# A change to a kernel

A Trainium2 kernel in Tile for eight cores. Each change is traced through the code before it is run; then its result is given, and at the end why.

## The inputs

From the reference program:

~~~python
kernel_name = 'mk_xattn_ffn_d1_seqx_r4_061976'
~~~

The reference program's inputs, by name, type and shape, before any split over the cores:

~~~text
x: bfloat16 [8, 256, 512]
ctx_2048: bfloat16 [8, 256, 512]
L0_xattn_Wq: bfloat16 [512, 512]
L0_xattn_Wk: bfloat16 [128, 512]
L0_xattn_Wv: bfloat16 [128, 512]
L0_xattn_Wfc: bfloat16 [512, 512]
L0_xattn_bfc: bfloat16 [512]
L0_ffn_gate_weight: bfloat16 [8, 512]
L0_ffn_gate_w: bfloat16 [8, 352, 512]
L0_ffn_up_w: bfloat16 [8, 352, 512]
L0_ffn_down_w: bfloat16 [8, 512, 352]
L0_ffn_sh_gate_w: bfloat16 [704, 512]
L0_ffn_sh_up_w: bfloat16 [704, 512]
L0_ffn_sh_down_w: bfloat16 [512, 704]
~~~

## The kernel

This version passes the check below. Parts that the changes do not touch are left out, as marked.

~~~python
from contextlib import ExitStack
import concourse.bass as bass
import concourse.tile as tile
from concourse import mybir
from concourse.libnrt import PhysicalAddress, get_dma_mask_from_physical, logical_to_physical_core_id
from concourse.masks import make_identity
from concourse.kernels.custom_comms.operand import DstId, remote_transfer
BF = mybir.dt.bfloat16
F32 = mybir.dt.float32
ALU = mybir.AluOpType
ACT = mybir.ActivationFunctionType
AX = mybir.AxisListType
ENG = mybir.EngineType
GROUPS = [list(range(8))]
ALL = ("core_a", "core_b", "hbm")
P = 128
FC = [(0, 128), (128, 128), (256, 96)]
OVER = 1e34
VMAX = 1e3
SHIFT = 180.0
NK = 32
LIMIT = 64
PIECES = [(0, 1, 4, 0, 2), (1, 4, 8, 0, 1), (2, 4, 8, 1, 2)]
def input_shard_spec():
    return {
        "x": (ALL, None, None),
        "ctx_2048": (ALL, None, None),
        "L0_ffn_gate_w": (ALL, None, None),
        "L0_ffn_up_w": (ALL, None, None),
        "L0_ffn_down_w": (ALL, None, None),
        "L0_ffn_sh_gate_w": ("hbm", ("core_a", "core_b")),
        "L0_ffn_sh_up_w": ("hbm", ("core_a", "core_b")),
        "L0_ffn_sh_down_w": (("core_a", "core_b"), "hbm"),
    }
def _mask(arm, r):
    first = arm.logical - arm.logical % 8
    src, dst = (logical_to_physical_core_id(first + i, arm.node_id_4, trn_type="TRN2") for i in (r, 0))
    return src, dst, get_dma_mask_from_physical(src, dst)
def kernel(tc: tile.TileContext, ins: dict, outs: list) -> None:
# ... lines 40 to 42 left out
    V, S, G, T = nc.vector, nc.scalar, nc.gpsimd, nc.tensor
    ORDERED = {ENG.PE, ENG.DVE, ENG.Activation}
    with ExitStack() as es:
# ... lines 46 to 51 left out
        xs = big.tile([P, 2, 512], BF, name="xs")
        cs = st0.tile([P, 2, 512], BF, name="cs")
        wk = st0.tile([P, 512], BF, name="wk")
        wq = st0.tile([P, 4, 512], BF, name="wq")
        rx = big.tile([P, 8192], BF, name="rx")
# ... lines 57 to 61 left out
        sgu = stage.tile([P, 2, 3, 128], BF, name="sgu")
# ... lines 63 to 65 left out
        bfc = stage.tile([1, 512], BF, name="bfc")
        rw = stage.tile([8, 512], BF, name="rw")
# ... lines 68 to 73 left out
        nc.sync.dma_start(out=wv, in_=ins["L0_xattn_Wv"][:, :])
        for w, nm in enumerate(("L0_ffn_sh_gate_w", "L0_ffn_sh_up_w")):
            nc.sync.dma_start(out=sgu[:, w, 0:2, :], in_=ins[nm][0:256, :].rearrange("(a p) d -> p a d", p=P))
            nc.sync.dma_start(out=sgu[:96, w, 2, :], in_=ins[nm][256:352, :])
# ... lines 78 to 87 left out
        dummy = st0.tile([P, 512], BF, name="dummy")
        identt = big.tile([P, P], BF, name="ident")
        ident = identt[:]
        Kp = big.tile([P, 8, 256], BF, name="Kp")
        KB = big.tile([P, 8, 4, NK], BF, name="KB")
        Qaug = big.tile([P, 2, 32, 32], BF, name="Qaug")
        selK = st0.tile([P, 8, 4, 32], BF, name="selK")
        shA = stage.tile([P, 1088], BF, name="shA")
        exA = [stage.tile([P, 8 * fn + 512], BF, name=f"exA{j}") for j, (f0, fn) in enumerate(FC)]
        V1 = big.tile([P, 2, 8, 17], BF, name="V1")
        nhalf = big.tile([P, 1], F32, name="nhalf")
        biasK = big.tile([P, 1], F32, name="biasK")
        V.memset(dummy[:], 0.0)
        G.memset(shA[:, 960:1088].bitcast(F32), 0.0)
        make_identity(nc, ident)
        G.memset(nhalf[:], -0.5)
        G.memset(selK[:].rearrange("p a b c -> p (a b c)").bitcast(F32), 0.0)
        G.memset(Qaug[:].rearrange("p a b c -> p (a b c)").bitcast(F32), 0.0)
        G.memset(Qaug[:, :, :, 17], SHIFT)
        G.memset(V1[:], 1.0)
        G.memset(exA[2][:, 768:1280].bitcast(F32), 0.0)
        ln, stats_done = {}, [False, False]
        def ln_stats(src, t, name):
            st = work.tile([P, 6], F32, name=name + "st")
            mv = work.tile([P, 2], F32, name=name + "mv")
            ve = work.tile([P, 1], F32, name=name + "ve")
            rs = work.tile([P, 1], F32, name=name + "rs")
            ln[name, t] = (mv, rs)
            V.bn_stats(out=st[:], in_=src)
            yield
            V.bn_aggr(out=mv[:], in_=st[:])
            yield
            V.tensor_scalar_add(ve[:], mv[:, 1:2], 1e-5)
            G.tensor_tensor(out=rs[:], in0=ve[:], in1=nhalf[:], op=ALU.pow)
        def evac(o, i, eng, scale=None):
            if eng == "v":
                if scale is None:
                    V.tensor_copy(o, i)
                else:
                    V.tensor_scalar_mul(o, i, scale)
            elif eng == "g":
                G.tensor_copy(o, i)
            elif scale is None:
                S.copy(o, i)
            else:
                S.mul(o, i, scale)
        xn = st0.tile([P, 2, 512], BF, name="xn")
        xnT = st0.tile([P, 4, 256], BF, name="xnT")
        cT = stage.tile([P, 4, 256], BF, name="cT")
        wkT = st0.tile([P, 4, P], BF, name="wkT")
        wvT = stage.tile([P, 4, P], BF, name="wvT")
        wqT = st0.tile([P, 4, 512], BF, name="wqT")
        kT = st0.tile([P, 256], BF, name="kT")
        wfcT = big.tile([P, 4, 512], BF, name="wfcT")
        rwT = big.tile([P, 4, 8], BF, name="rwT")
        a_sh = big.tile([P, 8, 1088], BF, name="a_sh")
        a_ex = [big.tile([P, 8, 8 * fn + 512], BF, name=f"a_ex{j}") for j, (f0, fn) in enumerate(FC)]
        QM0 = big.tile([P, 2, 8, 128], BF, name="QM0")
        cc_cm = tc.collective(replica_groups=GROUPS, sems=4,
                              shared_outs=[a_sh[:], a_ex[0][:], a_ex[1][:], a_ex[2][:]])
        cc = cc_cm.__enter__()
        sems = cc.sems
        arrivals = []
        def arrive():
            sem, inc, dst = arrivals.pop(0)
            cc.wait_inc(sem, inc, acquire=[dst])
        def bcast(i, dst, src):
            inc = cc.remote_dma_broadcast_einops(dst, src, remote_sem=sems[i], repeat="R p f -> S p R f")
            arrivals.append((sems[i], inc, dst))
        def tr4(pool, src, dst, n_in=P, n_out=P, eng="v", scale=None, name="pf"):
            pt = pool.tile([P, 4, 128], BF, name=name)
            for k in range(4):
                T.transpose(pt[:n_out, k, 0:n_in], src(k), identt[:n_in, 0:n_in])
            yield
            evac(dst, pt[:n_out, :, 0:n_in], eng, scale)
        def run(g):
            for _ in g:
                pass
        def rows(w, *idx):
            return lambda k: w[idx + (slice(k * 128, (k + 1) * 128),)]
        def qtr(pool, t, c0, n, dst, name="pf", eng="v"):
            pt = pool.tile([P, 4, 128], BF, name=name)
            for c in range(n):
                T.transpose(pt[:, c, :], Qaug[:, t, 4 * (c0 + c):4 * (c0 + c) + 4, :].rearrange("p h s -> p (h s)"), ident)
            yield
            evac(dst, pt[:, 0:n, :], eng)
        SC = {"v": "v", "a": "a", "g": "v"}
        def f_sgu(pool, g):
            pt = pool.tile([P, 2, 352], BF, name="pf")
            for w in range(2):
                for j, (f0, fn) in enumerate(FC):
                    T.transpose(pt[:, w, f0:f0 + fn], sgu[:fn, w, j, :], identt[:fn, 0:fn])
            yield
            evac(shA[:, 0:704].rearrange("p (w f) -> p w f", w=2), pt[:], g)
        def f_sd(pool, g):
            pt = pool.tile([P, 3, 128], BF, name="pf")
            for j, (f0, fn) in enumerate(FC):
                T.transpose(pt[:fn, j, :], sd[:, f0:f0 + fn], ident)
            yield
            evac(shA[:, 704:960].rearrange("p (a d) -> p a d", a=2), pt[:, 0:2, :], "a", 0.5)
            evac(shA[:96, 960:1088], pt[:96, 2, :], "a", 0.5)
            bcast(0, a_sh[:], shA[:])
# ... lines 190 to 194 left out
        def pj(shape):
            npj[0] += 1
            return psT.tile(shape, F32, name=f"st{npj[0] % 4}")
        def kproj(i, eng):
            kp2 = pj([P, 2, 256])
            for j in range(2):
                T.matmul(kp2[:, j, :], selK[:, 2 * i + j, :, :].rearrange("p r s -> p (r s)"), kT[:], start=True, stop=True)
            yield
            if eng == "v":
                V.tensor_scalar_add(Kp[:, 2 * i:2 * i + 2, :], kp2[:], biasK[:])
            else:
                S.activation(Kp[:, 2 * i:2 * i + 2, :], kp2[:], ACT.Identity, bias=biasK[:])
        def kdiag(c):
            for r in range(4):
                sl = slice(32 * r, 32 * r + 17)
                V.tensor_copy(KB[sl, c:c + 4, r, :], Kp[sl, c:c + 4, 0:NK])
        def qproj(t, eng, tile_):
            for k in range(4):
                T.matmul(tile_[:], xnT[:, k, t * 128:(t + 1) * 128], wqT[:, k, :], start=(k == 0), stop=(k == 3))
            yield
            evac(Qaug[:, t, :, 0:16], tile_[:].rearrange("p (h d) -> p h d", d=16), eng)
        def f_xnT(pool, t, g):
            return tr4(pool, rows(xn, slice(None), t), xnT[:, :, t * 128:(t + 1) * 128], eng=g, name="pf")
        def f_norm(t):
            V.tensor_scalar(xn[:, t, :], xs[:, t, :], ln["ln1", t][0][:, 0:1], ln["ln1", t][1][:], ALU.subtract, ALU.mult)
        def f_v(pool, t):
            vps = pool.tile([P, 512], F32, name="pf")
            for k in range(4):
                T.matmul(vps[:, 0:128], cT[:, k, t * 128:(t + 1) * 128], wvT[:, k, :], start=(k == 0), stop=(k == 3))
            yield
            evac(V1[:, t, :, 0:16], vps[:, 0:128].rearrange("p (g d) -> p g d", g=8), "v")
        fills = [lambda p, g: tr4(p, rows(wv, slice(None)), wvT[:], eng=g, name="pf"),
                 lambda p, g: f_v(p, 0), lambda p, g: f_v(p, 1),
                 ]
        def f_gate(pool, j, fn, w, off, g):
            v = exA[j][:, 0:8 * fn].rearrange("p (k w f) -> p k w f", k=4, w=2)
            return tr4(pool, lambda k: w[:fn, j, k * 128:(k + 1) * 128], v[:, :, off, :], n_in=fn, eng=g, name="pf")
        def f_down(pool, j, f0, fn, g):
            yield from tr4(pool, lambda k: dw[:, k, f0:f0 + fn],
                           exA[j][:fn, 8 * fn:8 * fn + 512].rearrange("p (k f) -> p k f", k=4), n_out=fn, eng=SC[g], scale=0.5, name="pf")
            bcast(1 + j, a_ex[j][:], exA[j][:])
        for j, (f0, fn) in enumerate(FC):
            fills += [lambda p, g, j=j, fn=fn: f_gate(p, j, fn, gw, 0, g), lambda p, g, j=j, fn=fn: f_gate(p, j, fn, uw, 1, g),
                      lambda p, g, j=j, f0=f0, fn=fn: f_down(p, j, f0, fn, g)]
        def f_bfcT(pool, g):
            pt = pool.tile([P, 512], F32, name="pf")
            for k in range(4):
                T.matmul(pt[:, k:k + 1], bfc[0:1, k * 128:(k + 1) * 128], onesm[0:1, 0:1], start=True, stop=True)
            yield
            evac(bfcT[:], pt[:, 0:4], "v")
        def f_wg(pool, g):
            pt = pool.tile([P, 512], F32, name="pf")
            ptv = pt[:, 0:32].rearrange("p (i e) -> p i e", i=4)
            for i in range(4):
                for a in range(4):
                    T.matmul(ptv[:, i, :], wfc[:, a, i * 128:(i + 1) * 128], rwT[:, a, :], start=(a == 0), stop=(a == 3))
            yield
            V.tensor_copy(wg32[:], ptv)
            V.tensor_copy(wg[:, 0], wg32[:])
            V.tensor_tensor(out=wg[:, 1], in0=wg32[:], in1=wg[:, 0], op=ALU.subtract)
        def f_L0(pool, g):
            pt = pool.tile([P, 512], F32, name="pf")
            for k in range(4):
                T.matmul(pt[:, 16:24], onesm[:], rwT[:, k, :], start=(k == 0), stop=(k == 3))
            for t in range(2):
                for k in range(4):
                    T.matmul(pt[:, 8 * t:8 * t + 8], xsT[:, k, t * 128:(t + 1) * 128], rwT[:, k, :], start=(k == 0), stop=False)
                for k in range(4):
                    T.matmul(pt[:, 8 * t:8 * t + 8], bfcT[:, k:k + 1].to_broadcast([P, P]), rwT[:, k, :], start=False, stop=(k == 3))
            yield
            V.tensor_copy(L0[:], pt[:, 0:16].rearrange("p (t e) -> p t e", t=2))
            V.tensor_scalar_mul(nsg[:], pt[:, 16:24], -1.0)
        fills += [lambda p, g, a=a: tr4(p, rows(wfc, slice(None), a), wfcT[:, :, a * 128:(a + 1) * 128], eng=g, name="pf") for a in range(4)]
        fills += [lambda p, g: tr4(p, rows(rw, slice(None)), rwT[:], n_in=8, eng=g, name="pf"), f_bfcT,
                  lambda p, g: tr4(p, rows(xs, slice(None), 0), xsT[:, :, 0:128], eng=g, name="pf"),
                  lambda p, g: tr4(p, rows(xs, slice(None), 1), xsT[:, :, 128:256], eng=g, name="pf"), f_wg, f_L0]
        def chain_a(t, pool, name, eng):
            ta = tr4(pool, rows(att, slice(None), t), attT[:, :, t * 128:(t + 1) * 128], eng=eng, name=name)
            next(ta)
            yield "x"
            run(ta)
            yield "x"
            pp = pool.tile([P, 512], F32, name=name)
            for k in range(4):
                T.matmul(pp[:], attT[:, k, t * 128:(t + 1) * 128], wfcT[:, k, :], start=(k == 0), stop=(k == 3))
            lg = pool.tile([P, 512], F32, name=name)
            for k in range(4):
                for p in range(2):
                    T.matmul(lg[:, 0:8], attT[:, k, t * 128:(t + 1) * 128], wg[:, p, k, :],
                             start=(k == 0 and p == 0), stop=(k == 3 and p == 1))
            yield "x"
            V.tensor_tensor(out=x1[:, t, :], in0=pp[:], in1=xb[:, t, :], op=ALU.add)
            z1 = work.tile([P, 8], F32, name="z1")
            V.tensor_tensor(out=z1[:], in0=lg[:, 0:8], in1=L0[:, t, :], op=ALU.add)
            yield
            yield from ln_stats(x1[:, t, :], t, "ln2")
            stats_done[t] = True
            mv, rs = ln["ln2", t]
            z = work.tile([P, 8], F32, name="z")
            ln["z", t] = z
            V.scalar_tensor_tensor(out=z[:], in0=nsg[:], scalar=mv[:, 0:1], in1=z1[:], op0=ALU.mult, op1=ALU.add)
        def chain_pre(t, pool, name, e0, e1):
            yield from chain_a(t, pool, name, e0)
            yield "x"
            yield "x"
            make_h(t, V)
            cb = chain_b(t)
            next(cb)
            yield "x"
            yield "x"
            th = tr4(pool, rows(h, slice(None), t), hT[:, :, t * 128:(t + 1) * 128], eng=e1, name=name)
            next(th)
            yield "x"
            run(th)
            overflow(t)
            yield from cb
        def chain_post(t, pool, name, e1):
            r = rank(t, pool, name)
            next(r)
            yield "x"
            onehot(t, next(r))
            yield "x"
            for k in range(4):
                g = gather(t, k, pool, name, e1[k])
                next(g)
                yield "x"
                run(g)
            yield "x"
            ts = slotsT(t, pool, name, "v")
            next(ts)
            yield "x"
            run(ts)
        def make_h(t, eng):
            mv, rs = ln["ln2", t]
            eng.tensor_scalar(h[:, t, :], x1[:, t, :], mv[:, 0:1], rs[:], ALU.subtract, ALU.mult)
        def chain_b(t):
            mv, rs = ln["ln2", t]
            z = ln["z", t]
            V.tensor_reduce(out=gsb[:, t, 0:4], in_=z[:].rearrange("p (g e) -> p g e", e=2), op=ALU.max, axis=AX.X)
            yield
            g8 = work.tile([P, 8], F32, name="g8")
            V.max(out=g8[:], in_=gsb[:, t, :])
            yield
            pen = work.tile([P, 4], F32, name="pen")
            V.tensor_scalar(pen[:], gsb[:, t, 0:4], g8[:, 1:2], -1e30, ALU.is_lt, ALU.mult)
            le = work.tile([P, 8], F32, name="le")
            V.tensor_scalar(le[:], z[:], g8[:, 0:1], rs[:], ALU.subtract, ALU.mult)
            ex = work.tile([P, 8], F32, name="ex")
            sm = work.tile([P, 1], F32, name="sm")
            S.activation(ex[:], le[:], ACT.Exp, accum_out=sm[:])
            yield
            me = work.tile([P, 8], F32, name="me")
            V.tensor_tensor(out=me[:].rearrange("p (g e) -> p g e", e=2), in0=z[:].rearrange("p (g e) -> p g e", e=2),
                            in1=pen[:].unsqueeze(2).to_broadcast([P, 4, 2]), op=ALU.add)
            yield
            M = work.tile([P, 8], F32, name="Ma")
            for i in range(2):
                m8 = work.tile([P, 8], F32, name=f"m8{i}")
                V.max(out=m8[:], in_=me[:])
                yield
                ix = work.tile([P, 8], mybir.dt.uint32, name=f"ix{i}")
                V.max_index(out=ix[:], in_max=m8[:], in_values=me[:])
                yield
                ixf = work.tile([P, 1], F32, name=f"ixf{i}")
                V.tensor_copy(ixf[:], ix[:, 0:1])
                yield
                if i == 0:
                    V.tensor_scalar(M[:], iota8[:], ixf[:], None, ALU.is_equal)
                    rsm = work.tile([P, 1], F32, name="rsm")
                    V.reciprocal(rsm[:], sm[:])
                    yield
                    me2 = work.tile([P, 8], F32, name="me2")
                    V.scalar_tensor_tensor(out=me2[:], in0=M[:], scalar=-2e30, in1=me[:], op0=ALU.mult, op1=ALU.add)
                    me = me2
                    yield
                else:
                    V.scalar_tensor_tensor(out=Mb[:, t, :], in0=iota8[:], scalar=ixf[:], in1=M[:], op0=ALU.is_equal, op1=ALU.add)
                    yield
            V.scalar_tensor_tensor(out=wt[:, t, :], in0=ex[:], scalar=rsm[:], in1=Mb[:, t, :], op0=ALU.mult, op1=ALU.mult)
        def rank(t, pool, name):
            rk = pool.tile([P, 512], F32, name=name)
            T.matmul(rk[:, 0:8], ltri[:], Mb[:, t, :], start=True, stop=True)
            T.matmul(rk[:, 8:16], onesm[:], Mb[:, t, :], start=True, stop=True)
            T.matmul(rk[:, 16:19], onesm[:], over[:, t, :], start=True, stop=True)
            yield
            rp = work.tile([P, 8], BF, name="rp")
            V.scalar_tensor_tensor(out=rp[:], in0=rk[:, 0:8], scalar=1.0, in1=Mb[:, t, :], op0=ALU.add, op1=ALU.mult)
            V.tensor_scalar(cnt[:, t, 0:8], rk[:, 8:16], 1.0, 64.0, ALU.max, ALU.min)
            V.tensor_reduce(out=cnt[:, t, 8:9], in_=rk[:, 8:19], op=ALU.max, axis=AX.X)
            yield rp
        def overflow(t):
            V.tensor_copy(smx[:, t, 2:3], vmx[:])
            V.tensor_scalar(over[:, t, :], smx[:, t, :], OVER, 256.0, ALU.is_gt, ALU.mult)
        def onehot(t, rp):
            V.tensor_tensor(out=oh[:, t], in0=iota1[:, 0:64].unsqueeze(1).to_broadcast([P, 8, 64]),
                            in1=rp[:].unsqueeze(2).to_broadcast([P, 8, 64]), op=ALU.is_equal)
            G.tensor_tensor(out=ohw[:, t], in0=oh[:, t], in1=wt[:, t, :].unsqueeze(2).to_broadcast([P, 8, 64]), op=ALU.mult)
        def gather(t, k, pool, name, eng):
            pg = pool.tile([P, 512], F32, name=name)
            T.matmul(pg[:], h[:, t, k * 128:(k + 1) * 128], oh[:, t].rearrange("p e s -> p (e s)"), start=True, stop=True)
            yield
            evac(hs[t][:, k, :], pg[:], eng)
        def slotsT(t, pool, name, eng):
            ohf = ohw[:, t].rearrange("p e s -> p (e s)")
            return tr4(pool, lambda k: ohf[:, k * 128:(k + 1) * 128], ohT[:, t], eng=eng, name=name)
        Es, ovs, QM1 = {}, {}, {}
        def stA(i):
            t, c = divmod(2 * i, 8)
            sp = psF.tile([P, 2, 4, NK], F32, name="pf")
            for j in range(2):
                T.matmul(sp[:, j], QM0[:, t, c + j, :], KB[:, c + j], start=True, stop=True)
            V.reduce_max(out=Qaug[:, t, 4 * c:4 * c + 8, 16], in_=sp[:].rearrange("p j r k -> p (j r) k"), axis=AX.X)
        def stB(i):
            t, c = divmod(2 * i, 8)
            QM1[i] = work.tile([P, 2, 128], BF, name="QM1", bufs=3)
            return qtr(psF, t, c, 2, QM1[i][:])
        def stC(i):
            t, c = divmod(2 * i, 8)
            sts = [psT.tile([P, 2, 2, 128], F32, name=f"st{r}") for r in range(4)]
            for j in range(2):
                for kt in range(2):
                    for r in range(4):
                        sl = slice(32 * r, 32 * r + 32)
                        T.matmul(sts[r][:, j, kt, :], Kp[sl, c + j, kt * 128:(kt + 1) * 128], QM1[i][sl, j, :],
                                 start=True, stop=True)
            for r in range(4):
                E = sEp.tile([P, 2, 2, 128], BF, name="E")
                S.activation(E[:], sts[r][:], ACT.Exp, scale=0.25)
                Es[i, r] = E
        def stD(i):
            t, c = divmod(2 * i, 8)
            if c % 4 == 0:
                ovs[i // 2] = psO.tile([P, 16, 17], F32, name="ov")
            ov = ovs[i // 2]
            for r in range(4):
                E = Es.pop((i, r))
# ... lines 431 to 434 left out
            if c % 4 == 2:
                rc = work.tile([P, 16], F32, name="rc")
                V.reciprocal(rc[:], ov[:, :, 16])
                V.tensor_reduce(out=smx[:, t, c // 4:c // 4 + 1], in_=ov[:, :, 16], op=ALU.max, axis=AX.X)
                V.tensor_tensor(out=att[:, t, (c // 4) * 256:(c // 4) * 256 + 256].rearrange("p (h d) -> p h d", d=16),
                                in0=ov[:, :, 0:16], in1=rc[:].unsqueeze(2).to_broadcast([P, 16, 16]), op=ALU.mult)
        def f_vmx(pool, g):
            V.tensor_reduce(out=vmx[:], in_=V1[:].rearrange("p a b c -> p (a b c)"), op=ALU.max, axis=AX.X, apply_absolute_value=True)
            V.tensor_scalar_mul(vmx[:], vmx[:], OVER / VMAX)
            yield
        c0 = chain_pre(0, psF, "pf", "v", "a")
        wvT_, v0_, v1_, *ex, w0, w1, w2, w3, rw_, bf_, xs0, xs1, wg_, l0_ = fills
        q1_ = lambda p, g: qproj(1, g, p.tile([P, 512], F32, name="pf"))
        qm_ = [lambda p, g, i=i: qtr(p, 1, 4 * i, 4, QM0[:, 1, 4 * i:4 * i + 4, :], eng=g) for i in range(2)]
        fills = [wvT_, v0_, v1_, lambda p, g: f_xnT(p, 1, g),
                 q1_, ex[0], ex[1], qm_[0],
# ... lines 451 to 454 left out
        def fill(engs):
            for g in engs:
                if fills:
                    run(fills.pop(0)(psF, g))
        def adv(nd=3):
            for _ in range(nd):
                if next(c0, "x") == "x":
                    return
        FILL = ["vvvv", "vvvv", "vvvv", "vvvvv", "vvvvv", "vvv", "vv", "", ""]
        def step(i):
            def more():
                if i >= LATE:
                    adv()
# ... lines 468 to 485 left out
        LATE = 5
        with tc.manual_schedule(engines=ORDERED):
            pd = psO.tile([P, 512], F32, name="ov")
# ... lines 489 to 553 left out
            stA(1)
        with tc.manual_schedule(engines={ENG.PE, ENG.Pool}):
            step(0)
            step(1)
        st0_cm.__exit__(None, None, None)
        mid = es.enter_context(tc.sbuf_pool(name="mid", bufs=1))
        sA = es.enter_context(tc.sbuf_pool(name="sA", bufs=2))
        onesm = mid.tile([P, P], BF, name="onesm")
        ltri = mid.tile([P, P], BF, name="ltri")
        iotai = mid.tile([P, P], mybir.dt.int32, name="iotai")
        iota1 = mid.tile([P, P], BF, name="iota1")
        iota8 = mid.tile([P, 8], F32, name="iota8")
        gsb = mid.tile([P, 2, 8], F32, name="gsb")
        att = mid.tile([P, 2, 512], BF, name="att")
        attT = mid.tile([P, 4, 256], BF, name="attT")
        xsT = mid.tile([P, 4, 256], BF, name="xsT")
        xb = mid.tile([P, 2, 512], F32, name="xb")
        x1 = mid.tile([P, 2, 512], F32, name="x1")
        h = mid.tile([P, 2, 512], BF, name="h")
        hT = mid.tile([P, 4, 256], BF, name="hT")
        oh = mid.tile([P, 2, 8, 64], BF, name="oh")
        ohw = mid.tile([P, 2, 8, 64], BF, name="ohw")
        ohT = mid.tile([P, 2, 4, P], BF, name="ohT")
        hs = [mid.tile([P, 4, 512], BF, name=f"hs{t}") for t in range(2)]
        wg = mid.tile([P, 2, 4, 8], BF, name="wg")
        wg32 = mid.tile([P, 4, 8], F32, name="wg32")
        bfcT = mid.tile([P, 4], BF, name="bfcT")
        L0 = mid.tile([P, 2, 8], F32, name="L0")
        nsg = mid.tile([P, 8], F32, name="nsg")
        wt = mid.tile([P, 2, 8], BF, name="wt")
        Mb = mid.tile([P, 2, 8], BF, name="Mb")
        cnt = mid.tile([P, 2, 9], mybir.dt.int32, name="cnt")
        vmx = mid.tile([P, 1], F32, name="vmx")
        over = mid.tile([P, 2, 3], BF, name="over")
        cnt8 = mid.tile([P, 1], mybir.dt.int32, name="cnt8")
        smx = mid.tile([P, 2, 3], F32, name="smx")
        fin = mid.tile([P, 2, 512], BF, name="fin")
        def tables():
# ... lines 592 to 598 left out
            for t in range(2):
                G.tensor_tensor(out=xb[:, t, :], in0=xs[:, t, :], in1=bfcB, op=ALU.add)
            G.memset(rx[:, 7904:8192].bitcast(F32), 0.0)
            for c0 in (3072, 4608):
                G.memset(rx[96:128, c0:c0 + 512].bitcast(F32), 0.0)
        with tc.manual_schedule(engines={ENG.PE, ENG.Pool}):
            step(2)
            tables()
            for i in range(3, 9):
                step(i)
        assert not fills
        run(c0)
        ps_cm.close()
        def silu_mul(b):
            gv, uv = (x_[:, 0:384] for x_ in b)
            th = sA.tile([P, 384], F32, name="th")
            S.activation(th[:], gv, ACT.Tanh, scale=0.5)
            yield
            sl = sA.tile([P, 384], F32, name="sl")
            V.scalar_tensor_tensor(out=sl[:], in0=th[:], scalar=1.0, in1=gv, op0=ALU.add, op1=ALU.mult)
            a = sA.tile([P, 384], BF, name="a", bufs=3)
            V.tensor_tensor(out=a[:], in0=uv, in1=sl[:], op=ALU.mult)
            yield a
        def shared_gu(t, hb, b):
            for j in range(3):
                for w in range(2):
                    c0 = w * 352 + j * 128
                    for k in range(4):
                        T.matmul(b[w][:, j * 128:(j + 1) * 128], a_sh[:, 2 * k + hb, c0:c0 + 128], hT[:, k, t * 128:(t + 1) * 128],
                                 start=(k == 0), stop=(k == 3))
        def shared_down(hb, a, acc_, first):
            for j, (f0, fn) in enumerate(FC):
                T.matmul(acc_[:], a[:fn, j * 128:(j + 1) * 128], a_sh[:fn, hb::2, 704 + j * 128:832 + j * 128],
                         start=(first and j == 0), stop=False)
        def pair_gu(t, q, b, sr=None):
            for ei in range(2):
                e = 2 * q + ei
                for j, (f0, fn) in enumerate(FC):
                    for w in range(2):
                        for k in range(4):
                            c0 = k * 2 * fn + w * fn
                            o = b[w][:, (2 * j + ei) * 64:(2 * j + ei) * 64 + 64]
                            i_ = hs[t][:, k, e * 64:(e + 1) * 64]
                            if sr is not None:
                                o, i_ = o.shape_from_register(sr[e]), i_.shape_from_register(sr[e])
                            T.matmul(o, a_ex[j][:, e, c0:c0 + P], i_, start=(k == 0), stop=(k == 3))
        def pair_down(q, a, y):
            for j, (f0, fn) in enumerate(FC):
                for ei in range(2):
                    T.matmul(y[64 * ei:64 * ei + 64, :], a[:fn, (2 * j + ei) * 64:(2 * j + ei) * 64 + 64],
                             a_ex[j][:fn, 2 * q + ei, 8 * fn:8 * fn + 512], start=(j == 0), stop=(j == 2))
        def pair_scatter(t, q, y, acc_, eng, last):
            ys = sA.tile([P, 512], BF, name="ys")
            evac(ys[:], y[:], eng)
            yield
            T.matmul(acc_[:], ohT[:, t, q, :], ys[:], start=False, stop=last)
        with tc.psum_pool(name="psA", bufs=1) as psA, tc.psum_pool(name="psY", bufs=3) as psY, \
                tc.psum_pool(name="psG", bufs=1) as psG, tc.manual_schedule(engines={ENG.Pool}):
            acc = [psA.tile([P, 512], F32, name="acc")]
            gu = [[psG.tile([P, 512], F32, name=f"gu{b}{w}") for w in range(2)] for b in range(2)]
            for b in gu:
                for w in range(2):
                    T.matmul(b[w][:], Kp[:, 0, 0:128], Qaug[:, 0, 0:16, :].rearrange("p h s -> p (h s)"), start=True, stop=True)
            sr = [T.shape_register(e) for e in range(8)]
            def counts(t):
                _, regs = nc.values_load_multi_w_load_instructions(cnt[0:1, t, 0:8], engines=[ENG.PE], min_val=1, max_val=64,
                                                                   skip_runtime_bounds_check_because="clamped to 1..64 when written")
                for i in range(2):
                    T.move_shape(sr[4 * i:4 * i + 4], [[(1, v)] for v in regs[4 * i:4 * i + 4]])
            def chain1():
                yield from chain_pre(1, psY, "py", "v", "a")
                yield "x"
                yield from chain_post(1, psY, "py", "vava")
            c0, c1 = chain_post(0, psY, "py", "vava"), chain1()
            def adv(nd=3):
                for c in (c0, c1):
                    for _ in range(nd):
                        if next(c, "x") == "x":
                            break
            units = [(t, kind, q) for t in range(2) for kind, n in (("s", 2), ("p", 4)) for q in range(n)]
            N = len(units)
            flag = None
            gs, sc = {}, {}
            for n in range(N + 2):
                if n == 0:
                    arrive()
                if n == 2:
                    run(c0)
                    while not stats_done[1] and next(c1, "end") != "end":
                        pass
                    while arrivals:
                        arrive()
                    cc_cm.__exit__(None, None, None)
                    cc = es.enter_context(tc.collective(replica_groups=GROUPS, sems=3, shared_outs=[every]))
                if n < N:
                    t, kind, q = units[n]
                    if (kind, q) == ("p", 0):
                        run((c0, c1)[t])
                        if t == 1:
                            V.tensor_reduce(out=cnt8[:], in_=cnt[:, :, 8], op=ALU.max, axis=AX.X)
                            flag = nc.values_load(cnt8[0:1, :], min_val=0, max_val=1 << 20,
                                                  skip_runtime_bounds_check_because="a sum of counts")
                        counts(t)
                    b = gu[n % 2]
                    if kind == "s":
                        shared_gu(t, q, b)
                    else:
                        pair_gu(t, q, b, sr)
                    gs[n] = silu_mul(b)
                    next(gs[n])
                if 0 <= n - 1 < N:
                    a = next(gs[n - 1])
                adv()
                if n - 2 in sc:
                    for _ in sc.pop(n - 2):
                        pass
                    t2, kind2, q2 = units[n - 2]
                    if q2 == 3:
                        V.tensor_tensor(out=fin[:, t2, :], in0=acc[t2][:], in1=x1[:, t2, :], op=ALU.add)
                        acc.append(psA.tile([P, 512], F32, name="acc") if t2 == 0 else None)
                adv()
                if 0 <= n - 1 < N:
                    t1, kind1, q1 = units[n - 1]
                    if kind1 == "s":
                        shared_down(q1, a, acc[t1], q1 == 0)
                    else:
                        y = psY.tile([P, 512], F32, name="py")
                        pair_down(q1, a, y)
                        sc[n - 1] = pair_scatter(t1, q1, y, acc[t1], "a", q1 == 3)
                        next(sc[n - 1])
                adv()
        def general():
            with tc.psum_pool(name="gS", bufs=1) as gS, tc.psum_pool(name="gT", bufs=2) as gT,                     tc.psum_pool(name="gO", bufs=1) as gO, tc.psum_pool(name="gF", bufs=1) as gF:
                for i in range(16):
                    t, c = divmod(i, 8)
                    for r in range(4):
                        sl = slice(32 * r, 32 * r + 32)
                        sp = gS.tile([P, 512], F32, name=f"gs{r}")
                        T.matmul(sp[:, 0:256], QM0[sl, t, c, :], Kp[sl, c, :], start=True, stop=True)
                        V.reduce_max(out=Qaug[:, t, 4 * c + r:4 * c + r + 1, 16], in_=sp[:, 0:256], axis=AX.X)
                    qm = work.tile([P, 2, 128], BF, name="QM1", bufs=3)
                    run(qtr(gF, t, c, 1, qm[:, 0:1, :]))
                    if c % 4 == 0:
                        ov = gO.tile([P, 16, 17], F32, name="gov")
                    for r in range(4):
                        sl = slice(32 * r, 32 * r + 32)
                        st = gT.tile([P, 2, 128], F32, name="gst")
                        for kt in range(2):
                            T.matmul(st[:, kt, :], Kp[sl, c, kt * 128:(kt + 1) * 128], qm[sl, 0, :], start=True, stop=True)
                        E = sEp.tile([P, 2, 2, 128], BF, name="E")
                        S.activation(E[:, 0], st[:], ACT.Exp, scale=0.25)
                        for kt in range(2):
                            T.matmul(ov[:, 4 * (c % 4) + r, :], E[:, 0, kt, :], V1[:, kt, c, :], start=(kt == 0), stop=(kt == 1))
                    if c % 4 == 3:
                        rc = work.tile([P, 16], F32, name="rc")
                        V.reciprocal(rc[:], ov[:, :, 16])
                        V.tensor_tensor(out=att[:, t, (c // 4) * 256:(c // 4) * 256 + 256].rearrange("p (h d) -> p h d", d=16),
                                        in0=ov[:, :, 0:16], in1=rc[:].unsqueeze(2).to_broadcast([P, 16, 16]), op=ALU.mult)
            with tc.psum_pool(name="gA", bufs=1) as gA, tc.psum_pool(name="gY", bufs=3) as gY:
                acc = gA.tile([P, 512], F32, name="gacc")
                b = [gA.tile([P, 512], F32, name=f"ggu{w}") for w in range(2)]
                for t in range(2):
                    run(chain_a(t, gY, "gy", "v"))
                    make_h(t, V)
                    run(chain_b(t))
                    r = rank(t, gY, "gy")
                    next(r)
                    rpk = mid.tile([P, 8], BF, name=f"rpk{t}")
                    V.tensor_copy(rpk[:], next(r)[:])
                    run(tr4(gY, rows(h, slice(None), t), hT[:, :, t * 128:(t + 1) * 128], name="gy"))
                    for hb in range(2):
                        shared_gu(t, hb, b)
                        *_, a = silu_mul(b)
                        shared_down(hb, a, acc, hb == 0)
                    for lo in range(2):
                        if lo:
                            V.tensor_scalar_add(rpk[:], rpk[:], -64.0)
                        onehot(t, rpk)
                        for k in range(4):
                            run(gather(t, k, gY, "gy", "v"))
                        run(slotsT(t, gY, "gy", "v"))
                        for q in range(4):
                            pair_gu(t, q, b)
                            *_, a = silu_mul(b)
                            y = gY.tile([P, 512], F32, name="gy")
                            pair_down(q, a, y)
                            run(pair_scatter(t, q, y, acc, "v", lo == 1 and q == 3))
                    V.tensor_tensor(out=fin[:, t, :], in0=acc[:], in1=x1[:, t, :], op=ALU.add)
        with tc.If(flag > LIMIT):
            general()
        for arm in tc.SwitchCoreId([ENG.Pool]):
            rank = arm.logical % 8
            if rank:
                src_core, dst_core, mask = _mask(arm, rank)
                pa = PhysicalAddress.from_phys(dst_core)
                for i, r0, r1, t0, t1 in PIECES:
                    if r0 <= rank < r1:
                        cc.remote_dma_fused([remote_transfer(
                            dst_ids=[DstId(rid=pa.rid, pnc=pa.pnc)], dma_engine_mask=mask, remote_sem=cc.sems[i].sem,
                            src=fin[:, t0:t1, :], dst=every[:, rank, t0:t1, :])])
            else:
                cc.wait_entry_barrier(synchronizes=[every])
                for i, r0, r1, t0, t1 in PIECES:
                    n_inc = sum(bin(_mask(arm, r)[2]).count("1") for r in range(r0, r1))
                    cc.wait_inc(cc.sems[i], n_inc, acquire=[every[:, r0:r1, t0:t1, :]])
        nc.sync.dma_start(out=out[0].rearrange("(t p) d -> p t d", p=P), in_=fin[:])
        q = 0
        for i, r0, r1, t0, t1 in PIECES:
            for r in range(r0, r1):
                (nc.scalar, nc.sync)[q % 2].dma_start(out=out[r].rearrange("(t p) d -> p t d", p=P)[:, t0:t1], in_=every[:, r, t0:t1, :])
                q += 1
~~~

## The check

Each version is built for the chip and then run in the instruction-level simulator with its race detector on. The run must end, and the outputs must be finite and agree with the reference within bounds. A version can fail by a data race, a semaphore race, a deadlock, NaN or inf, wrong values, a read of memory that it has not written, or a refusal by the build. The simulator fills memory that was never written with NaN and refuses most reads of bytes that still belong to an earlier tile. Tile gives a tile its slot at its first write; tiles of one tag take their slots in the order in which the code first writes them, while other ready work may be reordered; a deadlock over slots is found when the kernel is built. The race detector takes semaphore waits and drains, with what follows from them, as order. Queue order serves between TensorE's matmuls and transposes, except in the row-tile case below; on another engine it does not order a compute instruction's write after an earlier compute instruction's read, whatever the distance. It also counts as data races, when nothing orders them, two engines on one PSUM bank and 32-partition quadrant, reads included; two matmuls from different row tiles of one tiling mode into one bank and quadrant; and two Pool instructions in which different Q7 cores both read or both write the same 16 partitions, the cores being counted from each operand's start partition. A wait on an engine's compute instruction covers its earlier compute instructions. Most reads of SBUF or PSUM bytes last written under another tensor's name are refused, padding included.

## Change 1, to the kernel above

~~~diff
--- before.py
+++ after.py
@@ -106,7 +106,7 @@
         G.memset(Qaug[:, :, :, 17], SHIFT)
         G.memset(V1[:], 1.0)
         G.memset(exA[2][:, 768:1280].bitcast(F32), 0.0)
-        ln, stats_done = {}, [False, False]
+        ln, stats_done, h_done = {}, [False, False], [False, False]
         def ln_stats(src, t, name):
             st = work.tile([P, 6], F32, name=name + "st")
             mv = work.tile([P, 2], F32, name=name + "mv")
@@ -306,6 +306,7 @@
             next(th)
             yield "x"
             run(th)
+            h_done[t] = True
             overflow(t)
             yield from cb
         def chain_post(t, pool, name, e1):
@@ -379,8 +380,7 @@
             yield
             rp = work.tile([P, 8], BF, name="rp")
             V.scalar_tensor_tensor(out=rp[:], in0=rk[:, 0:8], scalar=1.0, in1=Mb[:, t, :], op0=ALU.add, op1=ALU.mult)
-            V.tensor_scalar(cnt[:, t, 0:8], rk[:, 8:16], 1.0, 64.0, ALU.max, ALU.min)
-            V.tensor_reduce(out=cnt[:, t, 8:9], in_=rk[:, 8:19], op=ALU.max, axis=AX.X)
+            V.tensor_reduce(out=cnt[:, t:t + 1], in_=rk[:, 8:19], op=ALU.max, axis=AX.X)
             yield rp
         def overflow(t):
             V.tensor_copy(smx[:, t, 2:3], vmx[:])
@@ -393,10 +393,17 @@
             pg = pool.tile([P, 512], F32, name=name)
             T.matmul(pg[:], h[:, t, k * 128:(k + 1) * 128], oh[:, t].rearrange("p e s -> p (e s)"), start=True, stop=True)
             yield
-            evac(hs[t][:, k, :], pg[:], eng)
+            evac(hs[:, k, :, t, :], pg[:].rearrange("p (e s) -> p e s", e=8), eng)
         def slotsT(t, pool, name, eng):
+            rs = slice(64 * t, 64 * t + 64)
+            pt = pool.tile([P, 8, 128], BF, name=name)
+            for e in range(8):
+                T.transpose(pt[rs, e, :], ohw[:, t, e, :], ident)
+            yield
+            evac(ohT[rs], pt[rs], eng)
+        def slotsP(t, pool, name, eng):
             ohf = ohw[:, t].rearrange("p e s -> p (e s)")
-            return tr4(pool, lambda k: ohf[:, k * 128:(k + 1) * 128], ohT[:, t], eng=eng, name=name)
+            return tr4(pool, lambda k: ohf[:, k * 128:(k + 1) * 128], ohP[:], eng=eng, name=name)
         Es, ovs, QM1 = {}, {}, {}
         def stA(i):
             t, c = divmod(2 * i, 8)
@@ -573,8 +580,9 @@
         hT = mid.tile([P, 4, 256], BF, name="hT")
         oh = mid.tile([P, 2, 8, 64], BF, name="oh")
         ohw = mid.tile([P, 2, 8, 64], BF, name="ohw")
-        ohT = mid.tile([P, 2, 4, P], BF, name="ohT")
-        hs = [mid.tile([P, 4, 512], BF, name=f"hs{t}") for t in range(2)]
+        ohT = mid.tile([P, 8, P], BF, name="ohT")
+        ohP = mid.tile([P, 4, P], BF, name="ohP")
+        hs = mid.tile([P, 4, 8, 2, 64], BF, name="hs")
         wg = mid.tile([P, 2, 4, 8], BF, name="wg")
         wg32 = mid.tile([P, 4, 8], F32, name="wg32")
         bfcT = mid.tile([P, 4], BF, name="bfcT")
@@ -582,7 +590,7 @@
         nsg = mid.tile([P, 8], F32, name="nsg")
         wt = mid.tile([P, 2, 8], BF, name="wt")
         Mb = mid.tile([P, 2, 8], BF, name="Mb")
-        cnt = mid.tile([P, 2, 9], mybir.dt.int32, name="cnt")
+        cnt = mid.tile([P, 2], mybir.dt.int32, name="cnt")
         vmx = mid.tile([P, 1], F32, name="vmx")
         over = mid.tile([P, 2, 3], BF, name="over")
         cnt8 = mid.tile([P, 1], mybir.dt.int32, name="cnt8")
@@ -630,41 +638,27 @@
             for j, (f0, fn) in enumerate(FC):
                 T.matmul(acc_[:], a[:fn, j * 128:(j + 1) * 128], a_sh[:fn, hb::2, 704 + j * 128:832 + j * 128],
                          start=(first and j == 0), stop=False)
-        def pair_gu(t, q, b, sr=None):
-            for ei in range(2):
-                e = 2 * q + ei
-                for j, (f0, fn) in enumerate(FC):
-                    for w in range(2):
-                        for k in range(4):
-                            c0 = k * 2 * fn + w * fn
-                            o = b[w][:, (2 * j + ei) * 64:(2 * j + ei) * 64 + 64]
-                            i_ = hs[t][:, k, e * 64:(e + 1) * 64]
-                            if sr is not None:
-                                o, i_ = o.shape_from_register(sr[e]), i_.shape_from_register(sr[e])
-                            T.matmul(o, a_ex[j][:, e, c0:c0 + P], i_, start=(k == 0), stop=(k == 3))
-        def pair_down(q, a, y):
+        def expert_gu(e, b):
             for j, (f0, fn) in enumerate(FC):
-                for ei in range(2):
-                    T.matmul(y[64 * ei:64 * ei + 64, :], a[:fn, (2 * j + ei) * 64:(2 * j + ei) * 64 + 64],
-                             a_ex[j][:fn, 2 * q + ei, 8 * fn:8 * fn + 512], start=(j == 0), stop=(j == 2))
-        def pair_scatter(t, q, y, acc_, eng, last):
+                for w in range(2):
+                    for k in range(4):
+                        c0 = k * 2 * fn + w * fn
+                        T.matmul(b[w][:, j * 128:(j + 1) * 128], a_ex[j][:, e, c0:c0 + P], hs[:, k, e].rearrange("p t s -> p (t s)"),
+                                 start=(k == 0), stop=(k == 3))
+        def expert_down(e, a, y):
+            for j, (f0, fn) in enumerate(FC):
+                T.matmul(y[:], a[:fn, j * 128:(j + 1) * 128], a_ex[j][:fn, e, 8 * fn:8 * fn + 512], start=(j == 0), stop=(j == 2))
+        def expert_scatter(e, y, acc_):
             ys = sA.tile([P, 512], BF, name="ys")
-            evac(ys[:], y[:], eng)
-            yield
-            T.matmul(acc_[:], ohT[:, t, q, :], ys[:], start=False, stop=last)
-        with tc.psum_pool(name="psA", bufs=1) as psA, tc.psum_pool(name="psY", bufs=3) as psY, \
+            evac(ys[:], y[:], "a")
+            yield
+            for t in range(2):
+                rs = slice(64 * t, 64 * t + 64)
+                T.matmul(acc_[t][:], ohT[rs, e, :], ys[rs, :], start=False, stop=(e == 7))
+        with tc.psum_pool(name="psA", bufs=1) as psA, tc.psum_pool(name="psY", bufs=2) as psY, \
                 tc.psum_pool(name="psG", bufs=1) as psG, tc.manual_schedule(engines={ENG.Pool}):
-            acc = [psA.tile([P, 512], F32, name="acc")]
+            acc = [psA.tile([P, 512], F32, name=f"acc{t}") for t in range(2)]
             gu = [[psG.tile([P, 512], F32, name=f"gu{b}{w}") for w in range(2)] for b in range(2)]
-            for b in gu:
-                for w in range(2):
-                    T.matmul(b[w][:], Kp[:, 0, 0:128], Qaug[:, 0, 0:16, :].rearrange("p h s -> p (h s)"), start=True, stop=True)
-            sr = [T.shape_register(e) for e in range(8)]
-            def counts(t):
-                _, regs = nc.values_load_multi_w_load_instructions(cnt[0:1, t, 0:8], engines=[ENG.PE], min_val=1, max_val=64,
-                                                                   skip_runtime_bounds_check_because="clamped to 1..64 when written")
-                for i in range(2):
-                    T.move_shape(sr[4 * i:4 * i + 4], [[(1, v)] for v in regs[4 * i:4 * i + 4]])
             def chain1():
                 yield from chain_pre(1, psY, "py", "v", "a")
                 yield "x"
@@ -675,9 +669,8 @@
                     for _ in range(nd):
                         if next(c, "x") == "x":
                             break
-            units = [(t, kind, q) for t in range(2) for kind, n in (("s", 2), ("p", 4)) for q in range(n)]
+            units = [("s", t, hb) for t in range(2) for hb in range(2)] + [("e", e, 0) for e in range(8)]
             N = len(units)
-            flag = None
             gs, sc = {}, {}
             for n in range(N + 2):
                 if n == 0:
@@ -691,42 +684,56 @@
                     cc_cm.__exit__(None, None, None)
                     cc = es.enter_context(tc.collective(replica_groups=GROUPS, sems=3, shared_outs=[every]))
                 if n < N:
-                    t, kind, q = units[n]
-                    if (kind, q) == ("p", 0):
-                        run((c0, c1)[t])
-                        if t == 1:
-                            V.tensor_reduce(out=cnt8[:], in_=cnt[:, :, 8], op=ALU.max, axis=AX.X)
-                            flag = nc.values_load(cnt8[0:1, :], min_val=0, max_val=1 << 20,
-                                                  skip_runtime_bounds_check_because="a sum of counts")
-                        counts(t)
+                    kind, i, hb = units[n]
                     b = gu[n % 2]
                     if kind == "s":
-                        shared_gu(t, q, b)
+                        while i == 1 and not h_done[1]:
+                            next(c1)
+                        shared_gu(i, hb, b)
                     else:
-                        pair_gu(t, q, b, sr)
+                        if i == 0:
+                            run(c1)
+                        expert_gu(i, b)
                     gs[n] = silu_mul(b)
                     next(gs[n])
                 if 0 <= n - 1 < N:
                     a = next(gs[n - 1])
                 adv()
                 if n - 2 in sc:
-                    for _ in sc.pop(n - 2):
-                        pass
-                    t2, kind2, q2 = units[n - 2]
-                    if q2 == 3:
-                        V.tensor_tensor(out=fin[:, t2, :], in0=acc[t2][:], in1=x1[:, t2, :], op=ALU.add)
-                        acc.append(psA.tile([P, 512], F32, name="acc") if t2 == 0 else None)
+                    run(sc.pop(n - 2))
                 adv()
                 if 0 <= n - 1 < N:
-                    t1, kind1, q1 = units[n - 1]
-                    if kind1 == "s":
-                        shared_down(q1, a, acc[t1], q1 == 0)
+                    kind, i, hb = units[n - 1]
+                    if kind == "s":
+                        shared_down(hb, a, acc[i], hb == 0)
                     else:
                         y = psY.tile([P, 512], F32, name="py")
-                        pair_down(q1, a, y)
-                        sc[n - 1] = pair_scatter(t1, q1, y, acc[t1], "a", q1 == 3)
+                        expert_down(i, a, y)
+                        sc[n - 1] = expert_scatter(i, y, acc)
                         next(sc[n - 1])
                 adv()
+            for t in range(2):
+                V.tensor_tensor(out=fin[:, t, :], in0=acc[t][:], in1=x1[:, t, :], op=ALU.add)
+            V.tensor_reduce(out=cnt8[:], in_=cnt[:], op=ALU.max, axis=AX.X)
+            flag = nc.values_load(cnt8[0:1, :], min_val=0, max_val=1 << 20, skip_runtime_bounds_check_because="a sum of counts")
+        def pair_gu(t, q, b):
+            for ei in range(2):
+                e = 2 * q + ei
+                for j, (f0, fn) in enumerate(FC):
+                    for w in range(2):
+                        for k in range(4):
+                            c0 = k * 2 * fn + w * fn
+                            T.matmul(b[w][:, (2 * j + ei) * 64:(2 * j + ei) * 64 + 64], a_ex[j][:, e, c0:c0 + P], hs[:, k, e, t, :],
+                                     start=(k == 0), stop=(k == 3))
+        def pair_down(q, a, y):
+            for j, (f0, fn) in enumerate(FC):
+                for ei in range(2):
+                    T.matmul(y[64 * ei:64 * ei + 64, :], a[:fn, (2 * j + ei) * 64:(2 * j + ei) * 64 + 64],
+                             a_ex[j][:fn, 2 * q + ei, 8 * fn:8 * fn + 512], start=(j == 0), stop=(j == 2))
+        def pair_scatter(q, y, acc_, last):
+            ys = sA.tile([P, 512], BF, name="ys")
+            evac(ys[:], y[:], "v")
+            T.matmul(acc_[:], ohP[:, q, :], ys[:], start=False, stop=last)
         def general():
             with tc.psum_pool(name="gS", bufs=1) as gS, tc.psum_pool(name="gT", bufs=2) as gT,                     tc.psum_pool(name="gO", bufs=1) as gO, tc.psum_pool(name="gF", bufs=1) as gF:
                 for i in range(16):
@@ -776,13 +783,13 @@
                         onehot(t, rpk)
                         for k in range(4):
                             run(gather(t, k, gY, "gy", "v"))
-                        run(slotsT(t, gY, "gy", "v"))
+                        run(slotsP(t, gY, "gy", "v"))
                         for q in range(4):
                             pair_gu(t, q, b)
                             *_, a = silu_mul(b)
                             y = gY.tile([P, 512], F32, name="gy")
                             pair_down(q, a, y)
-                            run(pair_scatter(t, q, y, acc, "v", lo == 1 and q == 3))
+                            pair_scatter(q, y, acc, lo == 1 and q == 3)
                     V.tensor_tensor(out=fin[:, t, :], in0=acc[:], in1=x1[:, t, :], op=ALU.add)
         with tc.If(flag > LIMIT):
             general()
~~~

### Trace

1. The diff, hunk by hunk.
 - `h_done` is added; `chain_pre` sets `h_done[t]` after `run(th)`.
 - `rank`: the eight clamped counts go; the maximum lands in `cnt[:, t:t + 1]`.
 - `gather` writes `hs[:, k, :, t, :]`. `slotsT` writes `ohT[rs]` through a `[P, 8, 128]` PSUM tile of tag `py`. `slotsP` (old form) writes `ohP`.
 - Tiles: `ohT` [P,8,P], new `ohP`, one `hs` [P,4,8,2,64], `cnt` [P,2].
 - `expert_gu/down/scatter` replace the pair routines in the main path. psY goes from 3 to 2 slots and psA holds `acc0` and `acc1`. The dummy `gu` matmuls and the shape registers go.
 - `units` becomes 4 shared units and 8 experts. `fin` and `flag` move behind the loop.
 - The pair routines return for `general()`.

2. PSUM space. psA has 2 banks, psY 2, psG 4 (`gu00` to `gu11`), which is 8 of 8. The old sum was 1 + 3 + 4 = 8. The new `slotsT` tile is 8·128·2 = 2048 bytes, exactly one bank. It fits.

3. SBUF. `hs` was 2·4·512·2 = 8192 bytes and is 4·8·2·64·2 = 8192. `ohT` stays at 2048. `ohP` adds 1024, and `cnt` shrinks from 72 to 8. Growth is under 1 KiB per partition; with pools in left-out lines the total cannot be formed.

4. Unit order by hand.
 - n=0 is ("s",0,0) after `arrive()` for `a_sh`; n=1 is ("s",0,1).
 - n=2 runs c0 out, advances c1 to `stats_done[1]`, takes the remaining arrivals, then handles ("s",1,0). Does `next(c1)` without a default raise? `h_done[1]` is set inside `chain_pre`, before `chain_post` begins, so c1 cannot be exhausted while the flag is false. On exit the `hT` evacuation for t=1 is already written in code, ahead of `shared_gu(1, ...)`.
 - n=4 is expert 0 and calls `run(c1)`, so `hs` and `ohT` hold both halves. The `a_ex` arrivals were taken at n=2.
 - n=11 is expert 7; n=12 does its down product; n=13 pops `sc[11]`. `range(N + 2)` ends at 13, so no scatter is left over.

5. Two slots for `py`: is there a cycle? `chain_a` writes `pp` and `lg` before reading either, while c0 may hold an unread `pg` or `rk`. Then `lg` needs the `pg` slot, whose `evac` comes later in code. Only Pool is manually scheduled here, so that evacuation can be issued first: it needs `pg` and a place in `hs`, nothing from `pp` or `lg`. Reads of `rk` need `Mb`, reads of `pp` need `xb`, reads of `lg` need `L0`, all produced earlier. A cycle through Pool would need a waiting reader that depends on a Pool instruction behind the blocked tile. The `ohw` product feeds the later `slotsT` write, not a read of an older `py` tile; the `pow` for t=1 follows `pp` but feeds `h` and softmax work, whose PSUM tiles come later. `y` is read by `evac` into `ys`; `ys` has two slots, freed by earlier scatters that need only `ohT` and `acc`. No cycle forms.

6. New `slotsT`. `T.transpose(pt[rs, e, :], ohw[:, t, e, :], ident)` takes [128,64] to [64,128], with K=128 and M=64, output at partition 0 or 64. The Trainium skill's tensor engine page ties the column tile to the output's start partition, with 0/32/64/96 allowed; 64 columns at 64 fit. Each output run is 128 bf16 elements starting at e·256 bytes, even in length and word-aligned, so pairs land at their addresses. `evac(ohT[rs], pt[rs], eng)` reads only written rows, and source and destination both start at 64t.

7. Expert layout. `hs[:, k, e]` is 2·64 contiguous columns, so column 64t+s is slot s of tile t. `expert_gu` fills columns j·128 to j·128+127 for j=0..2, all 384 that `silu_mul` reads. So are the removed dummy matmuls missed? They filled columns that the shape registers left unwritten; now every trip writes all 128. Shared units also write 3·128. For fn=96 the last weight slice is 672 to 800 of 1280, within the row; its extra outputs are dropped by `a[:fn]`. `expert_down` gives `y` row 64t+s, matching `ohT[64t+s, e, token]`. Unused slots have a zero one-hot, hence zero `hs`.

8. Accumulation. `acc[0]` opens at unit 0 (j=0, hb=0), `acc[1]` at unit 2. Each `start` covers 512 columns and 128 partitions of its own bank, so neither clears the other's bits. Later products use `start=False`; `stop` comes at e=7 in both. `fin` is read after that.

9. Row tiles in `expert_scatter`. K=64 slices put t=0 on rows 0–63 and t=1 on rows 64–127. Do two row tiles meet in one bank? The first writes only `acc[0]`, the second only `acc[1]`, in different banks. `shared_down` writes the same banks with K=128 or 96, the full-row mode, not another row tile of the 64-row mode. Before the first scatter PE also waits for `ys`, whose ScalarE copy waits for `expert_down` on PE. In the written order all shared products precede that; the same accumulator is a tracked dependency too. Successive scatters into one `acc` keep one row tile. Operands agree: both `ohT[rs]` and `ys[rs]` start at 64t.

10. Counts and flag. Both columns of `cnt` are written by `rank(0)` and `rank(1)` before n=4; the final reduce reads exactly [P,2]. Columns 8:19 of `rk` hold eight counts and three overflow sums, all written. The clamped counts have no reader left. Moving `flag` past `fin` keeps it before `tc.If`, and the load is on a tracked tile. The removed register loads only fed the shape moves.

11. General path. `gather` writes the t half before `pair_gu(t, q, b)` reads `hs[:, k, e, t, :]`; `slotsP` writes all of `ohP` before `pair_scatter` reads it. `pair_scatter` is now a plain function and is called without `run`. `pair_gu` writes all six 64-column blocks per bank. Names and shapes agree.

12. Weighing. The riskiest new access is the half-row scatter into accumulators first written in full-row mode; `T.matmul(acc_[t][:], ohT[rs, e, :], ys[rs, :], ...)` closes it by giving each row tile its own bank. The two-slot `py` rotation closes by independent readers. What remains open is under 1 KiB of SBUF growth and builder handling that is not visible. The forecast is a pass.

Verdict before the run: it passes the check (chance of passing: 82 in 100).

### Result

The version passed the check.

## Why change 1 passed

A near version read memory that it had not written, or went out of bounds:

~~~text
concourse.bass_interp.WorkerFailure: Worker process crashed during simulation: 1 (exit code 1), 3 (exit code 1), 5 (exit code 1), 6 (exit code 1), 8 (exit code 1)
Worker 1 raised RuntimeError: Attempt to read data for sbuf tensor hT_505 (id: 72) accessed memory that's potentially conflicting with
- wqT_167 (line 139, id: 32)
(The other workers' errors are in this exception's `raised`, and on stderr.)
~~~

From that version to this one:

~~~diff
--- before.py
+++ after.py
@@ -107,5 +107,5 @@
         G.memset(V1[:], 1.0)
         G.memset(exA[2][:, 768:1280].bitcast(F32), 0.0)
-        ln, stats_done = {}, [False, False]
+        ln, stats_done, h_done = {}, [False, False], [False, False]
         def ln_stats(src, t, name):
             st = work.tile([P, 6], F32, name=name + "st")
@@ -307,4 +307,5 @@
             yield "x"
             run(th)
+            h_done[t] = True
             overflow(t)
             yield from cb
@@ -687,4 +688,6 @@
                     b = gu[n % 2]
                     if kind == "s":
+                        while i == 1 and not h_done[1]:
+                            next(c1)
                         shared_gu(i, hb, b)
                     else:
~~~

The easiest place to break is unit 2, `("s", 1, 0)`, the first unit of t=1. `shared_gu` reads `hT[:, k, t * 128:(t + 1) * 128]`, and for t=1 only `chain_pre(1, ...)` writes that half ahead of the `general()` arm. At n=2 the code drives `c1` only `while not stats_done[1]`, a flag set inside `chain_a`, before `make_h` and before the transposes into `hT`. The near version then issued `shared_gu(1, ...)` with the second half of `hT` unwritten. `hT` belongs to `mid`, opened after `st0_cm.__exit__`, so its bytes can be `wqT`'s old ones, and the message names exactly `hT_505` and `wqT_167`. The message gives only the tensors, but among the printed lines only `shared_gu` reads `hT`, and the lines that differ only drive `c1` further ahead of its call for t=1, so the reader is that matmul.

Here `while i == 1 and not h_done[1]: next(c1)` runs first, and `h_done[t] = True` follows `run(th)`, so the evacuation into `hT` precedes the read in code and becomes its tracked dependency. `next(c1)` cannot run out, because the flag is set inside `chain_pre`, with all of `chain_post` still ahead.

The deciding rule comes from the check and the message: most reads of bytes last written under another name are refused, this matmul's among them. Tile orders a read after writes already in the code, and does not move a later write ahead of it.

On a chip. No chip run of this version is shown, and a pass in the simulator leaves that open.

The trace in hindsight. The forecast was right. Step 4 decided it: it ran the units by hand, stated that on exit "the `hT` evacuation for t=1 is already written in code, ahead of `shared_gu(1, ...)`", and showed that `next(c1)` cannot be exhausted. Step 12 ranks the half-row scatter as riskiest instead; that is a ranking, and step 9's reason for it stands, separate banks for the two row tiles. The aside in step 9, that the same accumulator "is a tracked dependency too", gives two TensorE instructions queue order only, which serves here: the shared products are in the full-row mode, not another row tile of the 64-row mode. The pass settles the open doubts of step 12 for the build: SBUF growth fits, and the two-slot `py` rotation of step 5 makes no cycle. Step 3 could form no space total because pool lines are left out. Whether the `general()` arm of step 11 executed is not shown.

To carry over. When work for one token tile is moved ahead of the point where its producer generator used to be run out, check that the generator has been driven past the write of each tile read, not only past an earlier milestone such as a statistics flag.
